# A change to a kernel

A Trainium2 kernel in Tile. Each change is traced through the code before it is run; then its result is given, and at the end why.

## The inputs

The reference program's inputs, by name, type and shape:

~~~text
x: float32 [8, 2048, 256]
adj: int32 [2048, 2048]
L0_gnn_Wq: float32 [256, 256]
L0_gnn_bq: float32 [256]
L0_gnn_Wk: float32 [256, 256]
L0_gnn_bk: float32 [256]
L0_gnn_Wv: float32 [256, 256]
L0_gnn_bv: float32 [256]
L0_gnn_Wo: float32 [256, 256]
L0_gnn_bo: float32 [256]
L0_gnn_gamma: float32 [256]
L0_gnn_beta: float32 [256]
L1_gnn_W: float32 [256, 256]
L1_gnn_a: float32 [128]
~~~

## The kernel

This version passes the check below. Parts that the changes do not touch are left out, as marked.

~~~python
from contextlib import ExitStack
import concourse.bass as bass
import concourse.tile as tile
from concourse import mybir
from concourse.masks import make_identity
from concourse._compat import with_exitstack
# ... lines 7 to 13 stand in the diff
P = 128
# ... lines 15 to 23 stand in the diff
    shape[axis] = n
    return ap.broadcast_to(shape)
def mean_rstd(nc, small, mv, n, tag):
    rstd = small.tile([P, n], F32, tag=tag, name=tag)
    nc.vector.tensor_scalar(rstd, mv[:, :, 1], EPS, None, ALU.add)
    nc.scalar.activation(rstd, rstd, AF.Sqrt)
    nc.vector.reciprocal(rstd, rstd)
    return rstd
def row_stats(nc, small, mv, row):
    st = small.tile([P, 6], F32, tag="st", name="st")
# ... lines 34 to 40 stand in the diff
    DH = F // H
    QB = 512
    NQB = N // QB
    NKT = N // P
    NCH = N // 256
# ... lines 46 to 105 stand in the diff
        nc.sync.dma_start(bcol[name], v.rearrange("(c p) -> p c", p=P))
    brow = {}
# ... lines 108 to 116 stand in the diff
            nc.vector.tensor_tensor(rest, rest, bo_parts[:, k, :], ALU.subtract)
# ... lines 118 to 194 stand in the diff
                ps[:, hh, :],
                ks[kt // NT][own, hp, (kt % NT) * P : (kt % NT + 1) * P],
                qs[qb][own, hp, :],
                start=True,
# ... lines 199 to 254 stand in the diff
                o[:, t, :], o[:, t, :], mv2[:, t, 0:1], rstd2[:, t : t + 1],
                ALU.subtract, ALU.mult,
            )
        nc.gpsimd.tensor_tensor(o, o, bcast(brow["gamma"], 1, NT), ALU.mult)
        nc.gpsimd.tensor_tensor(o, o, bcast(brow["beta"], 1, NT), ALU.add)
        nc.gpsimd.tensor_tensor(o, o, xb, ALU.add)
# ... lines 261 to 276 stand in the diff
            for hp in range(2):
# ... lines 278 to 311 stand in the diff
    B, N, F = out.shape
    H = 4
    D = F // H
    BLK = 512
    NB = N // BLK
    NT = BLK // P
    NI = N // P
    FC = F // P
    const = ctx.enter_context(tc.tile_pool(name="a_const", bufs=1))
    rows = ctx.enter_context(tc.tile_pool(name="a_rows", bufs=5))
    wide = ctx.enter_context(tc.tile_pool(name="a_wide", bufs=3))
    work = ctx.enter_context(tc.tile_pool(name="a_work", bufs=2))
    small = ctx.enter_context(tc.tile_pool(name="a_small", bufs=4))
    ps_big = ctx.enter_context(tc.tile_pool(name="a_ps_big", bufs=2, space=PSUM))
    ps_pj = ctx.enter_context(tc.tile_pool(name="a_ps_pj", bufs=1, space=PSUM))
    ps_o = ctx.enter_context(tc.tile_pool(name="a_ps_o", bufs=2, space=PSUM))
    def load_x(b, blk):
        xb = rows.tile([P, NT, F], F32, tag="x", name="x")
        nc.sync.dma_start(
            xb, x1[b][blk * BLK : (blk + 1) * BLK, :].rearrange("(t p) f -> p t f", p=P)
        )
        return xb
    first = [load_x(0, blk) for blk in range(NB)]
    w_sb = const.tile([P, FC, F], F32, tag="w", name="w")
    nc.sync.dma_start(w_sb, W.rearrange("(c p) f -> p c f", p=P))
    a_src = const.tile([P, 2], F32, tag="a_src", name="a_src")
    nc.vector.memset(a_src, 0.0)
    a_col = const.tile([P, 1], F32, tag="a_col", name="a_col")
    for hh in range(2):
        own = slice(hh * D, (hh + 1) * D)
        nc.sync.dma_start(a_src[own, hh : hh + 1], a[:D].unsqueeze(1))
        nc.sync.dma_start(a_col[own, :], a[D:].unsqueeze(1))
    a_dst = const.tile([P, P], F32, tag="a_dst", name="a_dst")
    nc.vector.tensor_copy(a_dst, a_col.broadcast_to([P, P]))
    mask = []
    for i in range(NI):
        raw = wide.tile([P, N], I32, tag="wide", name="adj_in")
        nc.sync.dma_start(raw, adj[i * P : (i + 1) * P, :])
        m = const.tile([P, N], BF16, tag=f"mask{i}", name=f"mask{i}")
        nc.vector.tensor_scalar(m, raw, 0.0, GONE, ALU.is_le, ALU.mult)
        mask.append(m)
    def pj():
        return ps_pj.tile([P, 1024], F32, tag="pj", name="pj")
    def project(xb):
        mv = small.tile([P, NT, 2], F32, tag="mv", name="mv", bufs=2)
        for t in range(NT):
            row_stats(nc, small, mv[:, t, :], xb[:, t, :])
        rstd = mean_rstd(nc, small, mv, NT, "rstd")
        ps = pj().rearrange("p (c f) -> p c f", c=2)
        for t in range(NT):
            h = work.tile([P, F], F32, tag="h", name="h")
            nc.vector.tensor_scalar(h, xb[:, t, :], mv[:, t, 0:1], 0.0, ALU.subtract, ALU.max)
            nc.scalar.activation(h, h, AF.Copy, scale=rstd[:, t : t + 1])
            for c in range(FC):
                nc.tensor.transpose(
                    ps[:, c, t * P : (t + 1) * P], h[:, c * P : (c + 1) * P], ident
                )
        hT = work.tile([P, FC, BLK], F32, tag="hT", name="hT", bufs=1)
        nc.scalar.copy(hT, ps)
        ps = pj().rearrange("p (t f) -> p t f", t=NT)
        for t in range(NT):
            for ic in range(FC):
                nc.tensor.matmul(
                    ps[:, t, :],
                    hT[:, ic, t * P : (t + 1) * P],
                    w_sb[:, ic, :],
                    start=(ic == 0),
                    stop=(ic == FC - 1),
                )
        qn = rows.tile([P, NT, F], F32, tag="qn", name="qn", bufs=7)
        nc.vector.tensor_copy(qn, ps)
        ps = pj().rearrange("p (c f) -> p c f", c=2)
        for oc in range(FC):
            for ic in range(FC):
                nc.tensor.matmul(
                    ps[:, oc, :],
                    w_sb[:, ic, oc * P : (oc + 1) * P],
                    hT[:, ic, :],
                    start=(ic == 0),
                    stop=(ic == FC - 1),
                )
        qT = rows.tile([P, FC, BLK], F32, tag="qT", name="qT", bufs=4)
        nc.scalar.copy(qT, ps)
        ps = pj()[:, : NT * H].rearrange("p (t h) -> p t h", h=H)
        for t in range(NT):
            for oc in range(FC):
                nc.tensor.matmul(
                    ps[:, t, 2 * oc : 2 * oc + 2],
# ... lines 400 to 404 left out
        es = small.tile([P, NT, H], F32, tag="es", name="es", bufs=8)
# ... lines 406 to 411 left out
        for two in range(NB // 2):
# ... lines 413 to 425 left out
    def attend(h, i, ed, ed02, blocks):
        es = blocks[i // NT][3]
# ... lines 428 to 431 left out
        top = small.tile([P, 1], F32, tag="top", name="top")
        nc.vector.tensor_tensor_reduce(
            e, e, mask[i], 1.0, NEG_MAX, ALU.add, ALU.max, top
        )
        nc.vector.tensor_scalar(top, top, -1.0, None, ALU.mult)
        return e, top
    def exponentials(e, top):
        den = small.tile([P, 1], F32, tag="den", name="den")
        nc.scalar.activation(e, e, AF.Exp, bias=top, accum_out=den)
        return den
    def turn(e):
        eT = []
        for half in range(2):
            ps = ps_big.tile([P, 8, P], F32, tag="eT", name="eT_ps")
            for k in range(8):
                j = half * 8 + k
                nc.tensor.transpose(ps[:, k, :], e[:, j * P : (j + 1) * P], ident)
            t = wide.tile([P, 8, P], F32, tag="eT", name="eT")
            nc.scalar.copy(t, ps)
            eT.append(t)
        return eT
    def weigh(h, eT, blocks):
        ps = ps_o.tile([P, D], F32, tag="o", name="o_ps")
        for j in range(NI):
            nc.tensor.matmul(
                ps,
                eT[j // 8][:, j % 8, :],
                blocks[j // NT][1][:, j % NT, h * D : (h + 1) * D],
                start=(j == 0),
                stop=(j == NI - 1),
            )
        return ps
    def finish(b, h, i, ps, den, blocks):
        r = small.tile([P, 1], F32, tag="r", name="r")
        nc.vector.reciprocal(r, den)
        lo = small.tile([P, D], F32, tag="lo", name="lo", bufs=2)
        hi = small.tile([P, D], F32, tag="hi", name="hi", bufs=2)
        nc.vector.tensor_scalar(lo, ps, r, 0.0, ALU.mult, ALU.min)
        nc.vector.tensor_scalar(hi, ps, r, 0.0, ALU.mult, ALU.max)
        nc.scalar.activation(lo, lo, AF.Exp)
        nc.gpsimd.tensor_scalar(lo, lo, -1.0, None, ALU.add)
        nc.gpsimd.tensor_tensor(hi, hi, lo, ALU.add)
        xb = blocks[i // NT][0]
        mine = xb[:, i % NT, h * D : (h + 1) * D]
        nc.gpsimd.tensor_tensor(mine, mine, hi, ALU.add)
        if h == H - 1 and i % NT == NT - 1:
            blk = i // NT
            nc.gpsimd.dma_start(
                out[b, blk * BLK : (blk + 1) * BLK, :].rearrange("(t p) f -> p t f", p=P), xb
            )
    blocks = [project(xb) for xb in first]
    steps = [(h, i) for h in range(H) for i in range(NI)]
    last = len(steps) - 1
    for b in range(B):
        eds = {0: destinations(0, blocks)}
        e, top = attend(*steps[0], *eds[0], blocks)
        den = exponentials(e, top)
        weighed = None
        following = []
        for n, (h, i) in enumerate(steps):
            if n < last:
                h1, i1 = steps[n + 1]
                e1, top1 = attend(h1, i1, *eds[h1], blocks)
            eT = turn(e)
            if n < last:
                den1 = exponentials(e1, top1)
            if n:
                finish(b, *steps[n - 1], *weighed, blocks)
            weighed = weigh(h, eT, blocks), den
            if i == NI // 2 and h + 1 < H:
                eds[h + 1] = destinations(h + 1, blocks)
            if h == H - 1 and i in (5, 9, 13) and b + 1 < B:
                following.append(project(load_x(b + 1, len(following))))
            e, den = e1, den1
        finish(b, *steps[last], *weighed, blocks)
        if b + 1 < B:
            following.append(project(load_x(b + 1, len(following))))
        blocks = following
@with_exitstack
def adj_preln_kernel(
    ctx: ExitStack,
    tc: tile.TileContext,
    x, adj, Wq, bq, Wk, bk, Wv, bv, Wo, bo, gamma, beta, W, a, out,
):
    nc = tc.nc
    B, N, F = x.shape
    const = ctx.enter_context(tc.tile_pool(name="const", bufs=1))
    dram = ctx.enter_context(tc.tile_pool(name="dram", bufs=1, space=bass.MemoryType.DRAM))
# ... lines 520 to 527 stand in the diff
]
_OUTS = [((8, 2048, 256), "float32")]
def kernel(**inputs):
    import numpy as _np
    import concourse.bacc as _bacc
    import concourse.tile as _tile
    from concourse import mybir as _mybir
    from concourse.bass_utils import run_bass_kernel_spmd as _run
    nc = _bacc.Bacc("TRN2", target_bir_lowering=False, num_devices=1)
    arrays, args = {}, []
    for name in _INS:
        v = _np.ascontiguousarray(inputs[name])
        arrays[f"in_{name}_dram"] = v
        args.append(
            nc.dram_tensor(
                f"in_{name}_dram", v.shape, _mybir.dt.from_np(v.dtype), kind="ExternalInput"
            ).ap()
        )
    for i, (shape, dtype) in enumerate(_OUTS):
        dt = _mybir.dt.from_np(_np.dtype(dtype))
        args.append(nc.dram_tensor(f"out_{i}_dram", shape, dt, kind="ExternalOutput").ap())
    with _tile.TileContext(nc) as tc:
        adj_preln_kernel(tc, *args)
    r = _run(nc, [arrays], core_ids=[0])
    got = tuple(r.results[0][f"out_{i}_dram"] for i in range(len(_OUTS)))
    return got[0]
~~~

## The check

Each version is built for the chip and then run in the instruction-level simulator with its race detector on. The run must end, and the outputs must be finite and agree with the reference within bounds. A version can fail by a data race, a semaphore race, a deadlock, NaN or inf, wrong values, a read of memory that it has not written, or a refusal by the build. The simulator fills memory that was never written with NaN and refuses most reads of bytes that still belong to an earlier tile. Tile gives a tile its slot at its first write; tiles of one tag take their slots in the order in which the code first writes them, while other ready work may be reordered; a deadlock over slots is found when the kernel is built.

## Change 1, to the kernel above

~~~diff
--- before.py
+++ after.py
@@ -7,7 +7,7 @@
 F32 = mybir.dt.float32
 BF16 = mybir.dt.bfloat16
 I32 = mybir.dt.int32
-F16 = mybir.dt.float16
+FP8 = mybir.dt.float8e5
 AF = mybir.ActivationFunctionType
 ALU = mybir.AluOpType
 PSUM = bass.MemoryType.PSUM
@@ -15,9 +15,9 @@
 EPS = 1e-5
 GONE = -float(2**53)
 NEG_MAX = -3.0e38
-LOW = 6.622076034545898e-05
-HIGH = 32128.0
-LOG_SCALE = 0.3774834562009426
+EDGE = 80.0
+FULL = 57344.0
+SHIFT = 30.0
 def bcast(ap, axis, n):
     ap = ap.unsqueeze(axis)
     shape = list(ap.shape)
@@ -34,7 +34,7 @@
     nc.vector.bn_stats(st, row)
     nc.vector.bn_aggr(mv, st)
 @with_exitstack
-def gnn_layer(ctx, tc, x, adj, Wq, bq, Wk, bk, Wv, bv, Wo, bo, gamma, beta, x1, ident):
+def gnn_layer(ctx, tc, x, adj, Wq, bq, Wk, bk, Wv, bv, Wo, bo, gamma, beta, x1, ident, dram):
     nc = tc.nc
     B, N, F = x.shape
     H = 4
@@ -46,60 +46,63 @@
     NT = QB // P
     FC = F // P
     const = ctx.enter_context(tc.tile_pool(name="g_const", bufs=1))
-    rows = ctx.enter_context(tc.tile_pool(name="g_rows", bufs=4))
+    rows = ctx.enter_context(tc.tile_pool(name="g_rows", bufs=6))
     work = ctx.enter_context(tc.tile_pool(name="g_work", bufs=2))
     small = ctx.enter_context(tc.tile_pool(name="g_small", bufs=4))
     ps_big = ctx.enter_context(tc.tile_pool(name="g_ps_big", bufs=2, space=PSUM))
-    ps_ctx = ctx.enter_context(tc.tile_pool(name="g_ps_ctx", bufs=1, space=PSUM))
-    def big(dtype=F32):
-        n = 1024 if dtype == F32 else 2048
-        return ps_big.tile([P, n], dtype, tag="big", name="big")
+    ps_one = ctx.enter_context(tc.tile_pool(name="g_ps_one", bufs=1, space=PSUM))
+    def aux(dtype=F32):
+        n = 512 if dtype == F32 else 1024
+        return ps_one.tile([P, n], dtype, tag="aux", name="aux")
     identb = const.tile([P, P], BF16, tag="identb", name="identb")
     nc.vector.tensor_copy(identb, ident)
     ones = const.tile([P, 32], F32, tag="ones", name="ones")
     nc.vector.memset(ones, 1.0)
     ones3 = const.tile([3, P], BF16, tag="ones3", name="ones3")
     nc.vector.memset(ones3, 1.0)
-    shift = const.tile([P, 1], F32, tag="shift", name="shift")
-    nc.vector.memset(shift, LOG_SCALE)
     def load_x(b, blk):
         xb = rows.tile([P, NT, F], F32, tag="x", name="x", bufs=3)
         nc.sync.dma_start(
             xb, x[b, blk * QB : (blk + 1) * QB, :].rearrange("(t p) f -> p t f", p=P)
         )
         return xb
+    stats = {}
     def statistics(b):
         mv = small.tile([P, NKT, 2], F32, tag="mv", name="mv", bufs=2)
         for blk in range(NQB):
             xb = load_x(b, blk)
             for t in range(NT):
                 row_stats(nc, small, mv[:, blk * NT + t, :], xb[:, t, :])
-        rstd = small.tile([P, NKT], F32, tag="rstd", name="rstd", bufs=2)
+                if t % 2:
+                    yield
+        rstd = small.tile([P, NKT], F32, tag="rstd", name="rstd", bufs=3)
         nc.vector.tensor_scalar(rstd, mv[:, :, 1], EPS, None, ALU.add)
         nc.scalar.activation(rstd, rstd, AF.Sqrt)
         nc.vector.reciprocal(rstd, rstd)
-        return mv, rstd
-    stats = {0: statistics(0)}
+        off = small.tile([P, NKT], F32, tag="off", name="off", bufs=3)
+        nc.vector.scalar_tensor_tensor(off, mv[:, :, 0], -1.0, rstd, ALU.mult, ALU.mult)
+        stats[b] = rstd, off
+        yield
     wT = {}
     for name, w in (("q", Wq), ("k", Wk), ("v", Wv), ("o", Wo)):
-        raw = work.tile([P, FC, F], F32, tag="part", name="w_raw")
+        raw = work.tile([P, FC, F], F32, tag="o", name="w_raw")
         nc.sync.dma_start(raw, w.rearrange("(c p) f -> p c f", p=P))
         if name == "o":
-            got = work.tile([P, FC, F], F32, tag="part", name="w_halves")
+            got = work.tile([P, FC, F], F32, tag="o", name="w_halves")
             for oc in range(FC):
                 nc.vector.tensor_copy(
                     got[:, oc, :].rearrange("p (s h d) -> p h s d", s=2, h=H),
                     raw[:, oc, :].rearrange("p (h s d) -> p h s d", s=2, h=H),
                 )
             raw = got
-        ps = big().rearrange("p (c f) -> p c f", c=2)
+        ps = aux().rearrange("p (c f) -> p c f", c=2)
         for oc in range(FC):
             for ic in range(FC):
                 nc.tensor.transpose(
                     ps[:, ic, oc * P : (oc + 1) * P], raw[:, oc, ic * P : (ic + 1) * P], ident
                 )
         wT[name] = const.tile([P, FC, F], F32, tag=f"w{name}", name=f"w{name}")
-        nc.scalar.copy(wT[name], ps[:, :, :F])
+        nc.scalar.copy(wT[name], ps)
     bcol = {}
     for name, v in (("q", bq), ("k", bk)):
         bcol[name] = const.tile([P, FC], F32, tag=f"b{name}", name=f"b{name}")
@@ -108,9 +111,9 @@
     for name, v in (("v", bv), ("gamma", gamma), ("beta", beta)):
         brow[name] = const.tile([P, F], F32, tag=f"r{name}", name=f"r{name}")
         nc.sync.dma_start(brow[name], v.partition_broadcast(P))
-    rest = work.tile([1, F], F32, tag="part", name="bo")
+    rest = work.tile([1, F], F32, tag="o", name="bo")
     nc.sync.dma_start(rest, bo.unsqueeze(0))
-    bo_parts = work.tile([1, 3, F], BF16, tag="r", name="bo_parts")
+    bo_parts = work.tile([1, 3, F], BF16, tag="o", name="bo_parts")
     for k in range(3):
         nc.vector.tensor_copy(bo_parts[:, k, :], rest)
         if k < 2:
@@ -118,77 +121,89 @@
     bo3 = const.tile([3, F], BF16, tag="bo3", name="bo3")
     nc.sync.dma_start(bo3, bo_parts)
     limit = [
-        const.tile([P, NKT, QB], F16, tag=f"limit{qb}", name=f"limit{qb}") for qb in range(NQB)
+        const.tile([P, NKT, QB], FP8, tag=f"limit{qb}", name=f"limit{qb}") for qb in range(NQB)
     ]
     def make_limit(qb):
         for t in range(NT):
             q0 = qb * QB + t * P
-            ps = big(BF16).rearrange("p (k q) -> p k q", q=P)
             for half in range(2):
                 a = rows.tile([P, 1024], I32, tag="E", name="adj_in", bufs=8)
                 nc.sync.dma_start(a, adj[q0 : q0 + P, half * 1024 : (half + 1) * 1024])
-                m = work.tile([P, 1024], BF16, tag="part", name="mask_in")
-                nc.vector.tensor_scalar(m, a, 0.0, None, ALU.not_equal)
+                m = work.tile([P, 1024], BF16, tag="o", name="mask_in")
+                nc.vector.tensor_scalar(m, a, 0.0, 2.0 * EDGE, ALU.not_equal, ALU.mult)
+                ps = aux(BF16).rearrange("p (k q) -> p k q", q=P)
                 for k in range(8):
-                    nc.tensor.transpose(
-                        ps[:, half * 8 + k, :], m[:, k * P : (k + 1) * P], identb
+                    nc.tensor.transpose(ps[:, k, :], m[:, k * P : (k + 1) * P], identb)
+                nc.scalar.activation(
+                    limit[qb][:, half * 8 : (half + 1) * 8, t * P : (t + 1) * P],
+                    ps, AF.Copy, bias=-EDGE, saturate=False,
+                )
+                yield
+    def project(b, qs, ks, vs):
+        rstd, off = stats[b]
+        for blk in range(NQB):
+            while b and here[0] < ((b - 1) * NQB + (NQB - 1 if blk > 1 else blk)) * NCH + 2 * blk - 2:
+                yield False
+            xb = load_x(b, blk)
+            hT = work.tile([P, FC, QB], F32, tag="hT", name="hT")
+            for two in range(NT // 2):
+                ps = aux().rearrange("p (t c r) -> p c t r", t=2, c=FC)
+                for u in range(2):
+                    t = 2 * two + u
+                    n = blk * NT + t
+                    h = work.tile([P, F], F32, tag="h", name="h")
+                    nc.scalar.activation(
+                        h, xb[:, t, :], AF.Relu, scale=rstd[:, n : n + 1], bias=off[:, n : n + 1]
                     )
-            nc.vector.tensor_scalar(
-                limit[qb][:, :, t * P : (t + 1) * P], ps, HIGH - LOW, LOW, ALU.mult, ALU.add
-            )
-            yield
-    def project(b, qs, ks, vs):
-        mv, rstd = stats[b]
-        for blk in range(NQB):
-            xb = load_x(b, blk)
-            ps = big().rearrange("p (c f) -> p c f", c=2)
-            for t in range(NT):
-                n = blk * NT + t
-                h = work.tile([P, F], F32, tag="h", name="h")
-                nc.vector.tensor_scalar(
-                    h, xb[:, t, :], mv[:, n, 0:1], rstd[:, n : n + 1], ALU.subtract, ALU.mult
-                )
-                for c in range(FC):
-                    nc.tensor.transpose(
-                        ps[:, c, t * P : (t + 1) * P], h[:, c * P : (c + 1) * P], ident
-                    )
-            hT = work.tile([P, FC, QB], F32, tag="hT", name="hT")
-            nc.scalar.activation(hT, ps, AF.Relu)
-            yield
+                    for c in range(FC):
+                        nc.tensor.transpose(
+                            ps[:, c, u, :], h[:, c * P : (c + 1) * P], ident
+                        )
+                nc.scalar.copy(
+                    hT[:, :, two * 256 : (two + 1) * 256].rearrange("p c (t r) -> p c t r", t=2), ps
+                )
+                yield
             for name, to in (("q", qs), ("k", ks)):
-                ps = big().rearrange("p (c f) -> p c f", c=2)
+                r = rows.tile(
+                    [P, FC, QB], F32, tag=name, name=f"{name}T", bufs=5 if name == "q" else 6
+                )
                 for oc in range(FC):
+                    ps = aux()
                     for ic in range(FC):
                         nc.tensor.matmul(
-                            ps[:, oc, :],
+                            ps,
                             wT[name][:, ic, oc * P : (oc + 1) * P],
                             hT[:, ic, :],
                             start=(ic == 0),
                             stop=(ic == FC - 1),
                         )
-                r = rows.tile([P, FC, QB], F32, tag=name, name=f"{name}T")
-                for oc in range(FC):
                     nc.scalar.activation(
-                        r[:, oc, :], ps[:, oc, :], AF.Identity, bias=bcol[name][:, oc : oc + 1]
+                        r[:, oc, :], ps, AF.Identity, bias=bcol[name][:, oc : oc + 1]
                     )
-                to.append(r)
+                    if oc == FC - 1:
+                        to.append(r)
+                    yield
+            r = rows.tile([P, NT, F], F32, tag="v", name="v")
+            for two in range(NT // 2):
+                ps = aux().rearrange("p (t f) -> p t f", t=2)
+                for u in range(2):
+                    t = 2 * two + u
+                    for ic in range(FC):
+                        nc.tensor.matmul(
+                            ps[:, u, :],
+                            hT[:, ic, t * P : (t + 1) * P],
+                            wT["v"][:, ic, :],
+                            start=(ic == 0),
+                            stop=(ic == FC - 1),
+                        )
+                nc.vector.tensor_tensor(
+                    r[:, 2 * two : 2 * two + 2, :], ps, bcast(brow["v"], 1, 2), ALU.add
+                )
+                if two == 1:
+                    vs.append(r)
                 yield
-            ps = big().rearrange("p (t f) -> p t f", t=NT)
-            for t in range(NT):
-                for ic in range(FC):
-                    nc.tensor.matmul(
-                        ps[:, t, :],
-                        hT[:, ic, t * P : (t + 1) * P],
-                        wT["v"][:, ic, :],
-                        start=(ic == 0),
-                        stop=(ic == FC - 1),
-                    )
-            r = rows.tile([P, NT, F], F32, tag="v", name="v")
-            nc.vector.tensor_tensor(r, ps, bcast(brow["v"], 1, NT), ALU.add)
-            vs.append(r)
-            yield
     def scores(qb, kt, hp, qs, ks):
-        ps = big().rearrange("p (h q) -> p h q", h=2)
+        ps = ps_big.tile([P, 2, QB], F32, tag="big", name="big")
         for hh in range(2):
             own = slice(hh * DH, (hh + 1) * DH)
             nc.tensor.matmul(
@@ -199,56 +214,74 @@
                 stop=True,
             )
         e = rows.tile([P, 2, QB], F32, tag="E", name="E", bufs=8)
-        nc.scalar.activation(e, ps, AF.Exp, scale=0.125, bias=shift)
         nc.vector.scalar_tensor_tensor(
-            e, e, LOW, bcast(limit[qb][:, kt, :], 1, 2), ALU.max, ALU.min
+            e, ps, -EDGE, bcast(limit[qb][:, kt, :], 1, 2), ALU.max, ALU.min
         )
+        nc.scalar.activation(e, e, AF.Exp, scale=0.125)
         return e
-    def weigh(kt, es, vs, sums, first):
+    def weigh(kt, es, vs, both, sums, first):
         for part in range(3):
             for h in range(H):
                 mine = slice(h * DH + 32 * part, h * DH + 32 * part + 32)
+                at = slice(32 * h, 32 * h + 32)
                 nc.tensor.matmul(
-                    sums[part][32 * h : 32 * h + 32, :],
+                    both[at, part, :] if part < 2 else sums[at, :],
                     vs[kt // NT][:, kt % NT, mine] if part < 2 else ones,
                     es[h // 2][:, h % 2, :],
                     start=first,
                     stop=not first,
                 )
-    def normalize(sums, acc, c):
+    def evacuate(both, sums):
+        c = work.tile([P, 2, QB], F32, tag="c", name="c", bufs=3)
+        nc.scalar.copy(c, both)
+        s = work.tile([P, QB], F32, tag="s", name="s")
+        nc.scalar.copy(s, sums)
+        held = dram.tile([H, QB], F32, tag="sums", name="sums", bufs=3)
+        nc.sync.dma_start(held, s[0:P:32, :])
+        got = small.tile([P, 16], F32, tag="sum", name="sum")
+        nc.sync.dma_start(got, held.rearrange("h (j i) -> (h j) i", i=16))
+        return c, got
+    def invert(got):
+        nc.vector.reciprocal(got, got)
+        held = dram.tile([H, QB], F32, tag="inv", name="inv", bufs=3)
+        nc.sync.dma_start(held.rearrange("h (j i) -> (h j) i", i=16), got)
         r = work.tile([P, QB], F32, tag="r", name="r")
-        nc.vector.reciprocal(r, sums[2])
-        to = acc if c == 0 else work.tile([P, 2, QB], F32, tag="part", name="part")
-        for part in range(2):
-            nc.vector.tensor_tensor(to[:, part, :], sums[part], r, ALU.mult)
-        if c:
-            nc.gpsimd.tensor_tensor(acc, acc, to, ALU.add)
+        for h in range(H):
+            nc.sync.dma_start(r[32 * h : 32 * h + 32, :], held[h, :].partition_broadcast(32))
+        return r
+    def accumulate(acc, c, r, first):
+        nc.vector.tensor_tensor(acc if first else c, c, bcast(r, 1, 2), ALU.mult)
+        if not first:
+            nc.gpsimd.tensor_tensor(acc, acc, c, ALU.add)
     def finish(b, qb, acc):
-        mv, rstd = stats[b]
+        rstd, off = stats[b]
         xb = load_x(b, qb)
-        ps = big().rearrange("p (t f) -> p t f", t=NT)
-        for t in range(NT):
-            for part in range(2):
-                nc.tensor.matmul(
-                    ps[:, t, :],
-                    acc[:, part, t * P : (t + 1) * P],
-                    wT["o"][:, part, :],
-                    start=(part == 0),
-                    stop=False,
-                )
-            nc.tensor.matmul(ps[:, t, :], ones3, bo3, start=False, stop=True)
-        o = work.tile([P, NT, F], F32, tag="o", name="o", bufs=1)
+        o = work.tile([P, NT, F], F32, tag="o", name="o")
         mv2 = small.tile([P, NT, 2], F32, tag="mv2", name="mv2", bufs=2)
-        for t in range(NT):
-            n = qb * NT + t
-            g = work.tile([P, F], F32, tag="h", name="g")
-            nc.vector.tensor_scalar(
-                g, xb[:, t, :], mv[:, n, 0:1], 0.0, ALU.subtract, ALU.max
-            )
-            nc.vector.scalar_tensor_tensor(
-                o[:, t, :], g, rstd[:, n : n + 1], ps[:, t, :], ALU.mult, ALU.add
-            )
-            row_stats(nc, small, mv2[:, t, :], o[:, t, :])
+        for two in range(NT // 2):
+            ps = aux().rearrange("p (t f) -> p t f", t=2)
+            for u in range(2):
+                t = 2 * two + u
+                n = qb * NT + t
+                for part in range(2):
+                    nc.tensor.matmul(
+                        ps[:, u, :],
+                        acc[:, part, t * P : (t + 1) * P],
+                        wT["o"][:, part, :],
+                        start=(part == 0),
+                        stop=False,
+                    )
+                nc.tensor.matmul(ps[:, u, :], ones3, bo3, start=False, stop=True)
+                nc.scalar.activation(
+                    o[:, t, :], xb[:, t, :], AF.Relu, scale=rstd[:, n : n + 1], bias=off[:, n : n + 1]
+                )
+            mine = o[:, 2 * two : 2 * two + 2, :]
+            nc.vector.tensor_tensor(mine, mine, ps, ALU.add)
+            yield
+            for u in range(2):
+                t = 2 * two + u
+                row_stats(nc, small, mv2[:, t, :], o[:, t, :])
+            yield
         rstd2 = mean_rstd(nc, small, mv2, NT, "rstd2")
         for t in range(NT):
             nc.vector.tensor_scalar(
@@ -261,16 +294,32 @@
         nc.sync.dma_start(
             x1[b][qb * QB : (qb + 1) * QB, :].rearrange("(t p) f -> p t f", p=P), o
         )
+        yield
+    aside = []
+    here = [0]
+    def advance():
+        while aside:
+            got = next(aside[0], aside)
+            if got is not aside:
+                return got is None
+            aside.pop(0)
+        return False
+    def drain(until=lambda: False):
+        while not until() and advance():
+            pass
+    qkv = {}
+    def batch(b):
+        yield from statistics(b)
+        qkv[b] = ([], [], [])
+        yield from project(b, *qkv[b])
     steps = [(b, qb, c) for b in range(B) for qb in range(NQB) for c in range(NCH)]
-    qkv = {0: ([], [], [])}
-    for _ in make_limit(0):
-        pass
-    for _ in project(0, *qkv[0]):
-        pass
-    aside = []
+    aside.append(make_limit(0))
+    drain()
+    aside.append(batch(0))
     accs = {}
     def prepared(step):
         b, qb, c = step
+        drain(lambda: b in qkv and len(qkv[b][1]) > c // 2)
         qs, ks, _ = qkv[b]
         for kt in (2 * c, 2 * c + 1):
             es = []
@@ -278,34 +327,333 @@
                 es.append(scores(qb, kt, hp, qs, ks))
             yield es
     ready = list(prepared(steps[0]))
-    for n, (b, qb, c) in enumerate(steps):
-        if b == 0 and c == 2 and qb + 1 < NQB:
-            aside.append(make_limit(qb + 1))
-        if (qb, c) == (NQB - 1, 0) and b + 1 < B:
-            stats[b + 1] = statistics(b + 1)
-        if (qb, c) == (NQB - 1, 2) and b + 1 < B:
-            qkv[b + 1] = ([], [], [])
-            aside.append(project(b + 1, *qkv[b + 1]))
-        if c == 0:
-            accs[qb] = work.tile([P, 2, QB], F32, tag="acc", name="acc")
-        sums = [
-            ps_ctx.tile([P, QB], F32, tag=f"ctx{k}", name=f"ctx{k}", bufs=2 if k == 0 else 1) for k in range(3)
-        ]
+    evacuated, inverted = [], []
+    for n in range(len(steps) + 2):
         coming = prepared(steps[n + 1]) if n + 1 < len(steps) else iter(())
         following = []
+        here[0] = n
+        if n < len(steps):
+            b, qb, c = steps[n]
+            if b == 0 and c == 0 and qb + 1 < NQB:
+                aside.append(make_limit(qb + 1))
+            if (qb, c) == (0, 2) and b + 1 < B:
+                aside.append(batch(b + 1))
+            drain(lambda: len(qkv[b][2]) > c // 2)
+            both = ps_one.tile([P, 2, QB], F32, tag="both", name="both")
+            sums = ps_one.tile([P, QB], F32, tag="sums", name="sums")
         for k in range(2):
             following += [e for e in (next(coming, None),) if e]
-            weigh(2 * c + k, ready[k], qkv[b][2], sums, k == 0)
-            while aside:
-                if next(aside[0], aside) is not aside:
-                    break
-                aside.pop(0)
-        normalize(sums, accs[qb], c)
+            if n < len(steps):
+                weigh(2 * c + k, ready[k], qkv[b][2], both, sums, k == 0)
+            if k == 1:
+                if inverted:
+                    (b0, qb0, c0), chunk, r = inverted.pop()
+                    if c0 == 0:
+                        accs[qb0] = work.tile([P, 2, QB], F32, tag="acc", name="acc")
+                    accumulate(accs[qb0], chunk, r, c0 == 0)
+                    if c0 == NCH - 1:
+                        aside.insert(0, finish(b0, qb0, accs[qb0]))
+                if evacuated:
+                    step, chunk, got = evacuated.pop()
+                    inverted.append((step, chunk, invert(got)))
+                if n < len(steps):
+                    evacuated.append((steps[n], *evacuate(both, sums)))
+            advance()
         ready = following
-        if c == 1 and n > NCH:
-            b0, qb0, _ = steps[n - 2]
-            finish(b0, qb0, accs[qb0])
-    finish(B - 1, NQB - 1, accs[NQB - 1])
+    drain()
+@with_exitstack
+def gat_fast(ctx, tc, x1, adj, W, a, out, ident, dram, verdict):
+    nc = tc.nc
+    B, N, F = out.shape
+    H = 4
+    D = F // H
+    BLK = 512
+    NB = N // BLK
+    NT = BLK // P
+    NI = N // P
+    FC = F // P
+    const = ctx.enter_context(tc.tile_pool(name="f_const", bufs=1))
+    rows = ctx.enter_context(tc.tile_pool(name="f_rows", bufs=6))
+    work = ctx.enter_context(tc.tile_pool(name="f_work", bufs=2))
+    small = ctx.enter_context(tc.tile_pool(name="f_small", bufs=2))
+    ps_ctx = ctx.enter_context(tc.tile_pool(name="f_ps_ctx", bufs=1, space=PSUM))
+    ps_pj = ctx.enter_context(tc.tile_pool(name="f_ps_pj", bufs=1, space=PSUM))
+    def pj(dtype=F32):
+        return ps_pj.tile([P, 1024 if dtype == F32 else 2048], dtype, tag="pj", name="pj")
+    identb = const.tile([P, P], BF16, tag="identb", name="identb")
+    nc.vector.tensor_copy(identb, ident)
+    ones = const.tile([P, 32], F32, tag="ones", name="ones")
+    nc.vector.memset(ones, 1.0)
+    worst = const.tile([P, 2], F32, tag="worst", name="worst")
+    nc.vector.memset(worst, 0.0)
+    mask = const.tile([P, NI, N], FP8, tag="mask", name="mask")
+    for i in range(NI):
+        raw = rows.tile([P, N], I32, tag="e", name="adj_in")
+        nc.sync.dma_start(raw, adj[i * P : (i + 1) * P, :])
+        m = work.tile([P, N], BF16, tag="z", name="mask_in", bufs=1)
+        nc.vector.tensor_scalar(m, raw, 0.0, None, ALU.is_gt)
+        ps = pj(BF16).rearrange("p (k q) -> p k q", q=P)
+        for k in range(NI):
+            nc.tensor.transpose(ps[:, k, :], m[:, k * P : (k + 1) * P], identb)
+        nc.scalar.activation(mask[:, :, i * P : (i + 1) * P], ps, AF.Copy, scale=FULL, saturate=False)
+    w_sb = const.tile([P, FC, F], F32, tag="w", name="w")
+    nc.sync.dma_start(w_sb, W.rearrange("(c p) f -> p c f", p=P))
+    a_sb = const.tile([P, 2, D], F32, tag="a", name="a")
+    nc.sync.dma_start(a_sb, a.rearrange("(s d) -> s d", s=2).partition_broadcast(P))
+    wa = const.tile([P, FC, 64], F32, tag="wa", name="wa")
+    nc.vector.memset(wa, 0.0)
+    for ic in range(FC):
+        for s in range(2):
+            prod = small.tile([P, H, D], F32, tag="prod", name="prod")
+            nc.vector.tensor_tensor(
+                prod, w_sb[:, ic, :].rearrange("p (h d) -> p h d", h=H), bcast(a_sb[:, s, :], 1, H), ALU.mult
+            )
+            nc.vector.tensor_reduce(
+                wa[:, ic, 32 * s : 32 * s + H], prod, mybir.AxisListType.X, ALU.add
+            )
+    def load_x(b):
+        xs = []
+        for blk in range(NB):
+            xb = rows.tile([P, NT, F], F32, tag="x", name="x", bufs=4)
+            nc.sync.dma_start(
+                xb, x1[b][blk * BLK : (blk + 1) * BLK, :].rearrange("(t p) f -> p t f", p=P)
+            )
+            xs.append(xb)
+        return xs
+    def stats(xs):
+        mv = small.tile([P, NI, 2], F32, tag="mv", name="mv")
+        for n in range(NI):
+            row_stats(nc, small, mv[:, n, :], xs[n // NT][:, n % NT, :])
+        return mv, mean_rstd(nc, small, mv, NI, "rstd")
+    def turn(blk, xs, mv, rstd):
+        ps = pj().rearrange("p (c f) -> p c f", c=2)
+        for t in range(NT):
+            n = blk * NT + t
+            h = work.tile([P, F], F32, tag="h", name="h")
+            nc.vector.tensor_scalar(
+                h, xs[blk][:, t, :], mv[:, n, 0:1], rstd[:, n : n + 1], ALU.subtract, ALU.mult
+            )
+            for c in range(FC):
+                nc.tensor.transpose(
+                    ps[:, c, t * P : (t + 1) * P], h[:, c * P : (c + 1) * P], ident
+                )
+        hT = work.tile([P, FC, BLK], F32, tag="hT", name="hT", bufs=1)
+        nc.scalar.activation(hT, ps, AF.Relu)
+        return hT
+    def queries(hT):
+        ps = pj().rearrange("p (t f) -> p t f", t=NT)
+        for t in range(NT):
+            for ic in range(FC):
+                nc.tensor.matmul(
+                    ps[:, t, :],
+                    hT[:, ic, t * P : (t + 1) * P],
+                    w_sb[:, ic, :],
+                    start=(ic == 0),
+                    stop=(ic == FC - 1),
+                )
+        qn = rows.tile([P, NT, F], F32, tag="qn", name="qn", bufs=8)
+        nc.scalar.copy(qn, ps)
+        return qn
+    def terms(blk, hT, er):
+        ps = pj()[:64, :BLK]
+        for ic in range(FC):
+            nc.tensor.matmul(
+                ps, wa[:, ic, :], hT[:, ic, :], start=(ic == 0), stop=(ic == FC - 1)
+            )
+        nc.vector.tensor_copy(er[:, blk * BLK : (blk + 1) * BLK], ps)
+    def spread(b, er):
+        nc.vector.tensor_reduce(er[:, N : N + 1], er[:, :N], mybir.AxisListType.X, ALU.max)
+        nc.vector.tensor_reduce(er[:, N + 1 : N + 2], er[:, :N], mybir.AxisListType.X, ALU.min)
+        held = dram.tile([2 * H, N + 2], F32, tag=f"er{b}", name=f"er{b}")
+        nc.sync.dma_start(held[:H, :], er[:H, :])
+        nc.sync.dma_start(held[H:, :], er[32 : 32 + H, :])
+        gm = small.tile([P, 2 * H, 2], F32, tag="gm", name="gm")
+        nc.sync.dma_start(gm, held[:, N:].partition_broadcast(P))
+        ps = pj().rearrange("p (n k) -> p n k", k=64)
+        for n in range(NI):
+            nc.tensor.transpose(ps[:, n, :], er[:, n * P : (n + 1) * P], ident[:64, :64])
+        off = small.tile([P, H], F32, tag="off", name="off")
+        nc.vector.tensor_scalar(off, gm[:, H:, 0], -0.2, -SHIFT, ALU.mult, ALU.add)
+        up = small.tile([P, 2, H], F32, tag="up", name="up")
+        nc.vector.tensor_tensor(up[:, 0, :], gm[:, :H, 0], gm[:, H:, 0], ALU.add)
+        nc.vector.tensor_tensor(up[:, 1, :], gm[:, H:, 0], gm[:, H:, 1], ALU.subtract)
+        nc.vector.tensor_scalar(up[:, 1, :], up[:, 1, :], 0.25, None, ALU.mult)
+        most = small.tile([P, 1], F32, tag="most", name="most")
+        nc.vector.tensor_reduce(most, up, mybir.AxisListType.XY, ALU.max)
+        nc.vector.tensor_tensor(worst[:, 0:1], worst[:, 0:1], most, ALU.max)
+        up_col = small.tile([P, NI, H], F32, tag="up_col", name="up_col")
+        low_col = small.tile([P, NI, H], F32, tag="low_col", name="low_col")
+        nc.vector.tensor_tensor(up_col, ps[:, :, 32 : 32 + H], bcast(off, 1, NI), ALU.add)
+        nc.vector.scalar_tensor_tensor(
+            low_col, ps[:, :, 32 : 32 + H], 0.2, bcast(off, 1, NI), ALU.mult, ALU.add
+        )
+        nc.scalar.activation(low_col, low_col, AF.Exp)
+        return held, up_col, low_col
+    def sources(held, hp):
+        es = []
+        for hh in range(2):
+            e = rows.tile([P, N], F32, tag="es", name="es", bufs=4)
+            nc.sync.dma_start(e, held[2 * hp + hh, :N].partition_broadcast(P))
+            es.append(e)
+        return es
+    def weights(jt, hp, es, up_col, low_col):
+        got = []
+        for hh in range(2):
+            h = 2 * hp + hh
+            e = rows.tile([P, N], F32, tag="e", name="e")
+            nc.scalar.activation(e, es[hh], AF.Exp, scale=0.8, bias=up_col[:, jt, h : h + 1])
+            nc.vector.scalar_tensor_tensor(
+                e, e, low_col[:, jt, h : h + 1], mask[:, jt, :], ALU.max, ALU.min
+            )
+            got.append(e)
+        return got
+    def weigh(jt, hp, es, qn, acc, den):
+        first, last = jt == 0, jt == NI - 1
+        for blk in range(NB):
+            for q in range(4):
+                nc.tensor.matmul(
+                    acc[32 * q : 32 * q + 32, blk, :],
+                    qn[jt // NT][:, jt % NT, hp * P + 32 * q : hp * P + 32 * q + 32],
+                    es[q // 2][:, blk * BLK : (blk + 1) * BLK],
+                    start=first,
+                    stop=last,
+                )
+        for s in range(2):
+            for q in range(4):
+                blk = 2 * s + q % 2
+                nc.tensor.matmul(
+                    den[32 * q : 32 * q + 32, s, :],
+                    ones,
+                    es[q // 2][:, blk * BLK : (blk + 1) * BLK],
+                    start=first,
+                    stop=last,
+                )
+    def evacuate(acc, den):
+        cT = work.tile([P, NB, BLK], F32, tag="cT", name="cT", bufs=1)
+        dT = work.tile([P, 2, BLK], F32, tag="dT", name="dT", bufs=1)
+        for blk in range(NB):
+            nc.scalar.copy(cT[:, blk, :], acc[:, blk, :])
+        for s in range(2):
+            nc.vector.tensor_copy(dT[:, s, :], den[:, s, :])
+        return cT, dT
+    def inverse(dT):
+        ps = pj().rearrange("p (s c q r) -> p s c q r", s=2, c=4, q=4)
+        for s in range(2):
+            for c in range(4):
+                nc.tensor.transpose(
+                    ps[:, s, c, :, :].rearrange("p q r -> p (q r)"), dT[:, s, c * P : (c + 1) * P], ident
+                )
+        r = small.tile([P, NI, 2], F32, tag="r", name="r")
+        for s in range(2):
+            for hh in range(2):
+                nc.vector.reciprocal(
+                    r.rearrange("p (s u c) h -> p s c u h", s=2, u=2)[:, s, :, :, hh],
+                    ps[:, s, :, 2 * hh : 2 * hh + 2, 0],
+                )
+        most = small.tile([P, 1], F32, tag="most", name="most_r")
+        nc.vector.tensor_reduce(most, r, mybir.AxisListType.XY, ALU.max)
+        nc.vector.tensor_tensor(worst[:, 1:2], worst[:, 1:2], most, ALU.max)
+        return r
+    def half(to, blk, hp):
+        mine = to[blk * BLK : (blk + 1) * BLK, hp * P : (hp + 1) * P]
+        return mine.rearrange("(t p) f -> p t f", p=P)
+    def finish(b, hp, two, cT, r):
+        ps = pj().rearrange("p (n f) -> p n f", f=P)
+        for n in range(8):
+            nc.tensor.transpose(
+                ps[:, n, :], cT[:, 2 * two + n // NT, (n % NT) * P : (n % NT + 1) * P], ident
+            )
+        xh = []
+        for k in range(2):
+            xh.append(work.tile([P, NT, P], F32, tag="xh", name="xh"))
+            nc.sync.dma_start(xh[k], half(x1[b], 2 * two + k, hp))
+        z = work.tile([P, 8, P], F32, tag="z", name="z", bufs=1)
+        nc.vector.tensor_tensor(
+            z.rearrange("p n (h d) -> p (n h) d", h=2),
+            ps.rearrange("p n (h d) -> p (n h) d", h=2),
+            bcast(r[:, 8 * two : 8 * two + 8, :].rearrange("p n h -> p (n h)"), 2, D),
+            ALU.mult,
+        )
+        low = work.tile([P, 8, P], F32, tag="low", name="low", bufs=1)
+        nc.scalar.activation(low, z, AF.Relu, scale=-1.0)
+        nc.scalar.activation(low, low, AF.Exp, scale=-1.0)
+        nc.vector.scalar_tensor_tensor(z, z, 0.0, low, ALU.max, ALU.add)
+        for k in range(2):
+            nc.vector.scalar_tensor_tensor(
+                xh[k], z[:, k * NT : (k + 1) * NT, :], -1.0, xh[k], ALU.add, ALU.add
+            )
+            nc.sync.dma_start(half(out[b], 2 * two + k, hp), xh[k])
+    def preparation(b, got):
+        xs = load_x(b)
+        mv, rstd = stats(xs)
+        er = work.tile([64, N + 2], F32, tag="er", name="er", bufs=1)
+        qn = []
+        for blk in range(NB):
+            hT = turn(blk, xs, mv, rstd)
+            yield
+            qn.append(queries(hT))
+            yield
+            terms(blk, hT, er)
+            yield
+        held, up_col, low_col = spread(b, er)
+        got.append((qn, held, up_col, low_col))
+        yield
+    def ending(b, hp, acc, den):
+        cT, dT = evacuate(acc, den)
+        yield
+        r = inverse(dT)
+        yield
+        for two in range(2):
+            finish(b, hp, two, cT, r)
+            yield
+    got = []
+    for _ in preparation(0, got):
+        pass
+    qn, held, up_col, low_col = got.pop()
+    es = {0: sources(held, 0)}
+    ready = weights(0, 0, es[0], up_col, low_col)
+    end = iter(())
+    for b in range(B):
+        prepare = iter(())
+        for hp in range(2):
+            acc = ps_ctx.tile([P, NB, BLK], F32, tag="acc", name="acc")
+            den = ps_ctx.tile([P, 2, BLK], F32, tag="den", name="den")
+            for jt in range(NI):
+                now = ready
+                if hp == 0 and jt == 4:
+                    es[1] = sources(held, 1)
+                if hp == 0 and jt == 5 and b + 1 < B:
+                    prepare = preparation(b + 1, got)
+                if jt + 1 < NI:
+                    ready = weights(jt + 1, hp, es[hp], up_col, low_col)
+                elif hp == 0:
+                    ready = weights(0, 1, es[1], up_col, low_col)
+                else:
+                    for _ in prepare:
+                        pass
+                    if got:
+                        after = got.pop()
+                        es = {0: sources(after[1], 0)}
+                        ready = weights(0, 0, es[0], after[2], after[3])
+                if next(end, end) is end:
+                    next(prepare, None)
+                weigh(jt, hp, now, qn, acc, den)
+            for _ in end:
+                pass
+            end = ending(b, hp, acc, den)
+            next(end)
+        if b + 1 < B:
+            qn, held, up_col, low_col = after
+    for _ in end:
+        pass
+    bad = small.tile([P, 2], F32, tag="bad", name="bad")
+    nc.vector.tensor_scalar(bad[:, 0:1], worst[:, 0:1], 50.0, None, ALU.is_gt)
+    nc.vector.tensor_scalar(bad[:, 1:2], worst[:, 1:2], 1e35, None, ALU.is_gt)
+    ps = pj()
+    nc.tensor.matmul(ps[:1, :2], ones[:, 0:1], bad, start=True, stop=True)
+    total = small.tile([1, 1], F32, tag="total", name="total")
+    nc.vector.tensor_reduce(total, ps[:1, :2], mybir.AxisListType.X, ALU.add)
+    nc.vector.tensor_scalar(verdict, total, 0.0, None, ALU.is_gt)
 @with_exitstack
 def gat_layer(ctx, tc, x1, adj, W, a, out, ident):
     nc = tc.nc
@@ -520,8 +868,11 @@
     ident = const.tile([P, P], F32, tag="ident", name="ident")
     make_identity(nc, ident)
     x1 = [dram.tile([N, F], F32, tag=f"x1_{b}", name=f"x1_{b}") for b in range(B)]
-    gnn_layer(tc, x, adj, Wq, bq, Wk, bk, Wv, bv, Wo, bo, gamma, beta, x1, ident)
-    gat_layer(tc, x1, adj, W, a, out, ident)
+    gnn_layer(tc, x, adj, Wq, bq, Wk, bk, Wv, bv, Wo, bo, gamma, beta, x1, ident, dram)
+    verdict = const.tile([1, 1], I32, tag="verdict", name="verdict")
+    gat_fast(tc, x1, adj, W, a, out, ident, dram, verdict)
+    with tc.If(nc.values_load(verdict, min_val=0, max_val=1) != 0):
+        gat_layer(tc, x1, adj, W, a, out, ident)
 _INS = [
     "x", "adj", "L0_gnn_Wq", "L0_gnn_bq", "L0_gnn_Wk", "L0_gnn_bk", "L0_gnn_Wv", "L0_gnn_bv",
     "L0_gnn_Wo", "L0_gnn_bo", "L0_gnn_gamma", "L0_gnn_beta", "L1_gnn_W", "L1_gnn_a",
~~~

### Trace

1. The hunks in order:
- Constants: `F16` becomes `FP8`; `LOW`/`HIGH`/`LOG_SCALE` become `EDGE`, `FULL`, `SHIFT`.
- `gnn_layer` takes `dram`. Pools: `rows` 6 deep, PSUM `ps_big` plus `ps_one` (tags `aux`, `both`, `sums`).
- `statistics` becomes a generator that stores `stats[b]`. Weight staging moves to tag `o`.
- `limit[qb]` is now FP8 [128,16,512]. `make_limit` yields once per half tile through `aux`.
- `project` yields per piece and waits on `here[0]`. `scores` clamps before `Exp`. `weigh` writes `both` and `sums`.
- `evacuate` and `invert` pass the sums and their reciprocals through DRAM, and `accumulate` applies them. `finish` is a generator.
- A queue `aside` with `advance` and `drain` drives the generators; the main loop is rewritten.
- New `gat_fast`, a `verdict` tile, and `gat_layer` under `tc.If`.

2. PSUM. In `gnn_layer`, `big` is 2 x 4 KiB, or 4 banks; `aux` takes 1, `both` 2, `sums` 1: 8 of 8. In `gat_fast`, `acc` takes 4, `den` 2 and `pj` 2: 8 of 8. It fits exactly.

3. SBUF of `gnn_layer`, bytes per partition.
- const: 256+128+256+8192+64+3072+512+32768 = 45248.
- rows: x 12288, E 32768, q 20480, k 24576, v 24576 = 114688.
- work: o 8192, hT 8192, h 2048, c 12288, s 4096, r 4096, acc 8192 = 47104.
- small: about 1216.
- With `ident` and `verdict` (544) the sum is 208800, under about 208 KiB.

4. SBUF of `gat_fast`.
- const: 32768+256+128+32+2048+512+512 = 36256.
- rows: e 49152, x 16384, qn 32768, es 32768 = 131072.
- work: z 4096, h 2048, hT 4096, er 8224, cT 8192, dT 4096, xh 4096, low 4096 = 38944.
- small: about 4224.
- With 544 outside, 211040. About 1,800 bytes remain, so space closes. The Trainium skill's SBUF page gives about 208 KiB usable.

5. Could `aux`, with one slot, be held across a yield by a suspended generator while another asks for it? In `make_limit` the activation reads it before `yield`. In `project` the copy, the `Identity` activation or the add reads it before `yield`. In `finish`, `nc.vector.tensor_tensor(mine, mine, ps, ALU.add)` stands before `yield`. No generator holds it across a yield.

6. Could tag `E` (8 slots) run out? `ready` holds 4 tiles, two more are written before `weigh` frees two, and `adj_in` adds one transient tile. At most 7 are live. Tag `x` (3 slots) holds one tile for a batch and one for `finish`. Both close.

7. Writers of `limit`. `scores` reads `bcast(limit[qb][:, kt, :], 1, 2)`, all 512 query columns. Its only writer is `make_limit(qb)`, which writes 128 columns (`t * P : (t + 1) * P`) and 8 key tiles per yield, so 8 yields fill it. `make_limit(0)` is emptied by `drain()` before `batch(0)` is queued. The later ones are queued by `aside.append(make_limit(qb + 1))`. Does anything make them finish before the first read? The `drain` in `prepared` tests only `b in qkv and len(qkv[b][1]) > c // 2`, and the one in the loop tests only `len(qkv[b][2]) > c // 2`. Neither tests `limit`. The order of `aside` therefore has to be counted.

8. Constants for the count: N = 2048, so NQB = 4, NT = 4, NCH = 8. `statistics` yields 9 times. `project` yields 2 (turn) + 2 (q) + 2 (k) + 2 (v) = 8 per block, 32 in all. The k list grows at positions 6, 14, 22, 30 and the v list at 8, 16, 24, 32. For b = 0 the `while b and ...` gate is never entered.

9. The trips:
- Before the loop: `list(prepared(steps[0]))` drains to position 6. `batch(0)` stays at the head of `aside`.
- n=0: `make_limit(1)` is appended behind `batch(0)`. The drain for v reaches 8, and the two `advance()` calls reach 10.
- n=1: preparing step 2 needs two k blocks, drained to 14; then 15, 16.
- n=2: `batch(1)` is appended; 17, 18.
- n=3: drain to 22; then 23, 24.
- n=4: 25, 26.
- n=5: drain to 30; then 31, 32.
- n=6: the first `advance()` pops the ended `batch(0)` and takes yield 1 of `make_limit(1)`; the second takes yield 2.
- n=7, k=0: `next(coming, None)` runs `prepared((0,1,0))`. The k list has 4 entries, so its drain does nothing.

10. At that point `make_limit(1)` has done t=0, both halves. Columns 0 to 127 of `limit[1]` are written and 128 to 511 are not. `scores(1, 0, 0, ...)` reads `limit[1][:, 0, :]`, columns 0 to 511. No earlier instruction writes those bytes: `limit1` has its own tag in `g_const`. Reordering of ready work cannot put the later write first, since in code order the read precedes it. This holds on every schedule.

11. A middle trip, qb=2. Yields 3 to 7 of `make_limit(1)` fall at n=7, n=8 and n=9 (k=0). At n=9, k=1, `aside.insert(0, finish(...))` goes ahead. Its 5 yields last through n=11, and yield 8 comes at n=12. Then `batch(1)` is the head, in `statistics`, for n=12 to 14. `make_limit(2)` was appended at n=8 behind it. At n=15, `prepared((0,2,0))` reads `limit[2]` with no write at all emitted. `batch(1)` also has a gate at block 2 (`yield False` while `here[0]` is below 26), and `advance` does not pass a generator that yields False. So `limit[2]` is read before its first write in code order. How the builder treats a tile without a slot is not shown, but the fault is the same kind.

12. Does that gate also starve the keys of batch 1? For b=1 the thresholds are -2, 8, 26 and 28, all open by n=31 when step 32 is prepared, so the gate alone does not starve them.

13. Remaining places. `weigh` writes 32-partition slices with `start=first` on each, so each quadrant has one group per bank in `both` and `sums`; the skill's PSUM page makes groups in different quadrants of one bank independent. In `gat_fast`, `er` rows 0 to 63 are all written because `wa` is zeroed first, and `held` is fully written from rows 0:4 and 32:36. `values_load(verdict, ...)` follows the write of `verdict`. No earlier fault appears there.

14. Weighing: space, PSUM and slot order close. The reads of `limit[1]` at n=7 and `limit[2]` at n=15 come before their writes on every schedule. The unwritten bytes hold NaN in the simulator, so NaN would be the consequence, and a refusal at build for `limit[2]` is the other possible appearance. The cause in each case is a read of memory never written. The forecast is failure of that kind.

Verdict before the run: it reads memory that it has not written, or goes out of bounds (chance of passing: 4 in 100).

### Result

The version read memory that it had not written, or went out of bounds.

~~~text
RuntimeError: Attempt to read data for sbuf tensor limit1_157 (id: 28) accessed memory that's partially uninitialized
~~~

## Trying a fix

Step 10 found it: the sbuf tensor limit1_157 (id 28) is `limit[1]`, and "partially uninitialized" fits columns 128 to 511, unwritten at n=7. Step 11 finds the same slip in `limit[2]`, so the queue order needs mending for every query block.

~~~diff
--- before.py
+++ after.py
@@ -314,5 +314,5 @@
         yield from project(b, *qkv[b])
     steps = [(b, qb, c) for b in range(B) for qb in range(NQB) for c in range(NCH)]
-    aside.append(make_limit(0))
+    aside += [make_limit(0), make_limit(1)]
     drain()
     aside.append(batch(0))
@@ -335,6 +335,6 @@
         if n < len(steps):
             b, qb, c = steps[n]
-            if b == 0 and c == 0 and qb + 1 < NQB:
-                aside.append(make_limit(qb + 1))
+            if b == 0 and c == 0 and 0 < qb < NQB - 1:
+                aside.insert(0, make_limit(qb + 1))
             if (qb, c) == (0, 2) and b + 1 < B:
                 aside.append(batch(b + 1))
~~~

`limit[1]` is filled before any score. `make_limit(2)`, put first at n=8, yields three times, waits behind five yields of `finish`, and ends at n=14, before its read at n=15. `make_limit(3)` ends at n=22, before n=23. Batch 1 starts later in places, but the drains still force its keys and values. No tile is added. The main risk is a later fault in `gat_fast` that the early stop hid. Chance of passing: 85 in 100.

The patched version passed the check.

The run confirms that the first read of `limit[1]` and the later limits now come after their writes. It was not run on a chip, and neither hunk was tested alone. The patch cures the fault, giving up the interleaving of `make_limit(1)` with the steps. `limit[1]` is now filled by the full `drain()` before the loop; for `limit[2]` and `limit[3]` the order still rests on counted yields, since neither drain condition tests `limit`. "every query block" is too wide: `limit[0]` was already full; `limit[1]` to `limit[3]` needed mending. "Batch 1 starts later in places" is wrong about its start: `batch(1)` is first advanced at n=6, where the code order of the failing version reaches it at n=12, and only some of its later pieces come later.

## Why change 1 failed

That `limit[1]` is read before `make_limit(1)` has issued all of its writes comes from the code; the message confirms a read of bytes in that tile not yet written. In the kernel before the change, `project(0, ...)` ran to its end before the loop and a limit needed 4 yields with nothing ahead of it, so `limit[1]` was full by n=3. A chip would clamp with leftover bytes: harmed by the code's own order (not run).

The trace in hindsight. Steps 7 to 10 decided it, and they hold. Step 14's "NaN would be the consequence" missed the form of the failure: the simulator stopped at the read itself. The message settles `limit[1]`. The second fault, `limit[2]` at n=15, did not show in a run of its own; the patched version removes it by putting `make_limit(2)` ahead of `batch(1)`. Step 11 left open how a tile without a slot is treated, and step 14's "a refusal at build for `limit[2]`" rests on that guess. The failing version was built and stopped only at run time, so no such refusal came.

To carry over. When producers become generators in a shared queue, check that every buffer a reader touches is either named in a drain condition, which a held generator ahead must not end too early, or filled before its first reader by a full drain or by the queue order, shown by a count of the yields its producer gets.
